# A change to a kernel

A Trainium2 kernel in Tile for eight cores. Each change is traced through the code before it is run; then its result is given, and at the end why.

## The inputs

From the reference program:

~~~python
kernel_name = 'mk_flamingo_gated_d1_seqx_r8_808dc8'
~~~

The reference program's inputs, by name, type and shape, before any split over the cores:

~~~text
x: bfloat16 [2, 512, 128]
ctx_1024: bfloat16 [2, 32, 128]
g_xattn: bfloat16 [1]
g_ffn: bfloat16 [1]
L0_xattn_Wq: bfloat16 [128, 128]
L0_xattn_bq: bfloat16 [128]
L0_xattn_Wk: bfloat16 [128, 128]
L0_xattn_bk: bfloat16 [128]
L0_xattn_Wv: bfloat16 [128, 128]
L0_xattn_bv: bfloat16 [128]
L0_xattn_Wo: bfloat16 [128, 128]
L0_ffn_Wg: bfloat16 [8, 128]
L0_ffn_W1: bfloat16 [8, 128, 512]
L0_ffn_b1: bfloat16 [8, 512]
L0_ffn_W2: bfloat16 [8, 512, 128]
L0_ffn_b2: bfloat16 [8, 128]
~~~

## The kernel

This version passes the check below.

~~~python
import numpy as np
import ml_dtypes
from concourse import mybir
import concourse.bass as bass
BF = mybir.dt.bfloat16
F32 = mybir.dt.float32
ACT = mybir.ActivationFunctionType
ALU = mybir.AluOpType
AX = mybir.AxisListType
def input_shard_spec():
    return {
        "x": (("core_a",), ("core_b", "hbm"), None),
        "ctx_1024": (("core_a",), None, None),
    }
def _consts():
    ident = np.eye(128, dtype=np.float32)
    p = np.arange(128)[:, None]
    h = np.arange(16)[None, :]
    mask = (p // 8 == h).astype(np.float32)
    emask = np.stack([(h == 4 * j + p // 32) for j in range(4)], axis=1).astype(np.float32)
    return np.concatenate([ident, mask, emask.reshape(128, 64)], axis=1).astype(ml_dtypes.bfloat16)
def kernel(tc, ins, outs):
    nc = tc.nc
    out = outs[0]
    x, ctx = ins["x"], ins["ctx_1024"]
    Wq, Wk, Wv, Wo = (ins["L0_xattn_" + n] for n in ("Wq", "Wk", "Wv", "Wo"))
    bq, bk, bv = (ins["L0_xattn_" + n] for n in ("bq", "bk", "bv"))
    Wg, W1, b1, W2, b2 = (ins["L0_ffn_" + n] for n in ("Wg", "W1", "b1", "W2", "b2"))
    cdram = nc.inline_tensor(_consts(), name="kconsts")
    with tc.sbuf_pool(name="sb", bufs=1) as sb, tc.psum_pool(name="ps", bufs=1) as ps:
        def S(shape, dt, name):
            return sb.tile(shape, dt, name=name)
        x_sb = S([128, 128], BF, "x_sb")
        ctx_sb = S([32, 128], BF, "ctx_sb")
        wk_sb, wq_sb, wv_sb, wo_sb = (S([128, 128], BF, n) for n in ("wk_sb", "wq_sb", "wv_sb", "wo_sb"))
        cst = S([128, 208], BF, "cst")
        brow = S([1, 384], BF, "brow")
        grow = S([1, 2], BF, "grow")
        wg_sb = S([8, 128], BF, "wg_sb")
        b1_sb = S([8, 512], BF, "b1_sb")
        b2_sb = S([8, 128], BF, "b2_sb")
        w1_sb = S([128, 8, 512], BF, "w1_sb")
        w2_sb = S([128, 8, 4, 128], BF, "w2_sb")
        nc.sync.dma_start(out=ctx_sb[:], in_=ctx[0])
        nc.scalar.dma_start(out=x_sb[:], in_=x[0])
        nc.sync.dma_start(out=wk_sb[:], in_=Wk[:, :])
        nc.scalar.dma_start(out=cst[:], in_=cdram[:, :])
        nc.sync.dma_start(out=wq_sb[:], in_=Wq[:, :])
        nc.gpsimd.dma_start(out=brow[:, 0:128], in_=bk[None, :])
        nc.gpsimd.dma_start(out=brow[:, 128:256], in_=bq[None, :])
        nc.sync.dma_start(out=wv_sb[:], in_=Wv[:, :])
        nc.sync.dma_start(out=wo_sb[:], in_=Wo[:, :])
        nc.gpsimd.dma_start(out=brow[:, 256:384], in_=bv[None, :])
        nc.gpsimd.dma_start(out=grow[:, 0:1], in_=ins["g_xattn"][None, :])
        nc.gpsimd.dma_start(out=grow[:, 1:2], in_=ins["g_ffn"][None, :])
        nc.gpsimd.dma_start(out=b1_sb[:], in_=b1[:, :])
        nc.gpsimd.dma_start(out=wg_sb[:], in_=Wg[:, :])
        nc.gpsimd.dma_start(out=b2_sb[:], in_=b2[:, :])
        for e in range(0, 8, 4):
            nc.sync.dma_start(out=w1_sb[:, e:e + 4, :], in_=W1[e:e + 4].rearrange("e h i -> h e i"))
        for e in range(0, 8, 4):
            nc.sync.dma_start(out=w2_sb[:, e:e + 4], in_=W2[e:e + 4].rearrange("e (p c) h -> p e c h", c=4))
        ident = cst[:, 0:128]
        mask16 = cst[:, 128:144]
        emask = cst[:, 144:208].rearrange("p (j h) -> p j h", j=4)
        ones = S([1, 128], BF, "ones")
        nc.vector.memset(ones[:], 1.0)
        eps = S([128, 1], F32, "eps")
        nc.vector.memset(eps[:], 1e-5)
        mhalf = S([128, 1], F32, "mhalf")
        nc.vector.memset(mhalf[:], -0.5)
        E16 = S([16, 16, 32], BF, "E16")
        nc.gpsimd.tensor_copy(E16[:], cst[0:16, 0:16].unsqueeze(2).to_broadcast([16, 16, 32]))
        E16f = E16[:].rearrange("p h m -> p (h m)")
        nc.scalar.preload_act_table_set("exp_and_others")
        def rstd(var_ap, name):
            v = S([128, 1], F32, name + "v")
            nc.vector.tensor_scalar(v[:], var_ap, 1e-5, None, op0=ALU.add)
            r = S([128, 1], F32, name + "r")
            nc.gpsimd.tensor_tensor(r[:], v[:], mhalf[:], op=ALU.pow)
            return r
        def bank(n, dt, name):
            return ps.tile([128, 512 if dt == F32 else 1024], dt, name=name, offset=2048 * n)
        tA = bank(0, BF, "tA")
        tB = bank(4, BF, "tB")
        m1 = bank(1, F32, "m1")
        nc.tensor.transpose(tA[:, 0:32], ctx_sb[:], ident[0:32, 0:32])
        nc.tensor.transpose(tA[:, 128:256], wk_sb[:], ident)
        ctxT = S([128, 32], BF, "ctxT")
        nc.vector.tensor_copy(ctxT[:], tA[:, 0:32])
        wkT = S([128, 128], BF, "wkT")
        nc.scalar.copy(wkT[:], tA[:, 128:256])
        nc.tensor.transpose(tA[:, 256:384], wq_sb[:], ident)
        wqT = S([128, 128], BF, "wqT")
        nc.scalar.copy(wqT[:], tA[:, 256:384])
        kt = m1[:, 0:32]
        nc.tensor.matmul(kt, brow[:, 0:128], ones[:, 0:32], start=True, stop=False)
        nc.tensor.matmul(kt, wkT[:], ctxT[:], start=False, stop=True)
        ktb = S([128, 32], BF, "ktb")
        nc.scalar.copy(ktb[:], kt)
        KB = S([128, 16, 32], BF, "KB")
        nc.vector.tensor_tensor(KB[:], ktb[:].unsqueeze(1).to_broadcast([128, 16, 32]),
                                mask16.unsqueeze(2).to_broadcast([128, 16, 32]), op=ALU.mult)
        st1 = S([128, 6], F32, "st1")
        nc.vector.bn_stats(st1[:], x_sb[:])
        mv1 = S([128, 2], F32, "mv1")
        nc.vector.bn_aggr(mv1[:], st1[:])
        r1 = rstd(mv1[:, 1:2], "l1")
        xn = S([128, 128], BF, "xn")
        nc.vector.tensor_scalar(xn[:], x_sb[:], mv1[:, 0:1], r1[:], op0=ALU.subtract, op1=ALU.mult)
        nc.tensor.transpose(tB[:, 0:128], xn[:], ident)
        xnT = S([128, 128], BF, "xnT")
        nc.vector.tensor_copy(xnT[:], tB[:, 0:128])
        qp = m1[:, 256:384]
        nc.tensor.matmul(qp, brow[:, 128:256], ones[:], start=True, stop=False)
        nc.tensor.matmul(qp, wqT[:], xnT[:], start=False, stop=True)
        qT = S([128, 128], BF, "qT")
        nc.vector.tensor_copy(qT[:], qp)
        sc = ps.tile([128, 16, 32], F32, name="sc", offset=4096)
        KBf = KB[:].rearrange("p h m -> p (h m)")
        nc.tensor.matmul(sc[:].rearrange("p h m -> p (h m)"), qT[:], KBf, start=True, stop=True)
        nmax = S([128, 16], BF, "nmax")
        nc.vector.tensor_reduce(nmax[:], sc[:], AX.X, ALU.max, negate=True)
        sT = bank(3, F32, "sT")
        for j in range(4):
            nc.tensor.matmul(sT[:, 128 * j:128 * j + 128], KBf[:, 128 * j:128 * j + 128], qT[:],
                             start=(j == 0), stop=False, skip_group_check=True)
        nc.tensor.transpose(tB[0:16, 512:640], nmax[:], ident)
        nmT = S([16, 128], BF, "nmT")
        nc.vector.tensor_copy(nmT[:], tB[0:16, 512:640])
        for j in range(4):
            nc.tensor.matmul(sT[:, 128 * j:128 * j + 128], E16f[:, 128 * j:128 * j + 128], nmT[:],
                             start=False, stop=(j == 3), skip_group_check=True)
        pT = S([128, 512], BF, "pT")
        nc.scalar.activation(pT[:], sT[:], ACT.Exp, scale=8 ** -0.5)
        nc.tensor.transpose(tA[:, 384:512], wv_sb[:], ident)
        wvT = S([128, 128], BF, "wvT")
        nc.scalar.copy(wvT[:], tA[:, 384:512])
        ctxT4 = S([128, 4, 32], BF, "ctxT4")
        nc.gpsimd.tensor_copy(ctxT4[:], ctxT[:].unsqueeze(1).to_broadcast([128, 4, 32]))
        v4 = m1[:, 128:256]
        nc.tensor.matmul(v4, ones[:], brow[:, 256:384], start=True, stop=False, skip_group_check=True)
        nc.tensor.matmul(v4, ctxT4[:].rearrange("p j m -> p (j m)"), wvT[:], start=False, stop=True, skip_group_check=True)
        v4b = S([128, 128], BF, "v4b")
        nc.scalar.copy(v4b[:], v4)
        VBE = S([128, 4, 144], BF, "VBE")
        nc.gpsimd.tensor_copy(VBE[:, :, 128:144], emask)
        for j in range(4):
            nc.vector.tensor_tensor(VBE[:, j, 0:128].rearrange("p (h d) -> p h d", h=16),
                                    v4b[:].rearrange("p (h d) -> p h d", h=16),
                                    emask[:, j].unsqueeze(2).to_broadcast([128, 16, 8]), op=ALU.mult)
        gps = m1[:, 384:386]
        nc.tensor.matmul(gps, ones[:], grow[:], start=True, stop=True)
        tg = S([128, 2], F32, "tg")
        nc.scalar.activation(tg[:], gps, ACT.Tanh)
        wop = tA[:, 512:640]
        nc.tensor.transpose(wop, wo_sb[:], ident)
        woT = S([128, 128], BF, "woT")
        nc.vector.tensor_scalar(woT[:], wop, tg[:, 0:1], None, op0=ALU.mult)
        nc.tensor.transpose(tA[:, 640:648], wg_sb[:], ident[0:8, 0:8])
        wgT = S([128, 8], BF, "wgT")
        nc.vector.tensor_copy(wgT[:], tA[:, 640:648])
        av = ps.tile([128, 144], F32, name="av", offset=5 * 2048)
        for j in range(4):
            nc.tensor.matmul(av[:], pT[:, 128 * j:128 * j + 128], VBE[:, j], start=(j == 0), stop=(j == 3))
        rs = S([128, 16], F32, "rs")
        nc.vector.reciprocal(rs[:], av[:, 128:144])
        o_n = S([128, 128], BF, "o_n")
        nc.vector.tensor_tensor(o_n[:].rearrange("p (h d) -> p h d", h=16),
                                av[:, 0:128].rearrange("p (h d) -> p h d", h=16),
                                rs[:].unsqueeze(2).to_broadcast([128, 16, 8]), op=ALU.mult)
        nc.tensor.transpose(tB[:, 128:256], o_n[:], ident)
        oT = S([128, 128], BF, "oT")
        nc.vector.tensor_copy(oT[:], tB[:, 128:256])
        x2 = bank(6, F32, "x2")
        nc.tensor.matmul(x2[:, 0:128], ident, x_sb[:], start=True, stop=False)
        nc.tensor.matmul(x2[:, 0:128], oT[:], woT[:], start=False, stop=True)
        st2 = S([128, 6], F32, "st2")
        nc.vector.bn_stats(st2[:], x2[:, 0:128])
        mv2 = S([128, 2], F32, "mv2")
        nc.vector.bn_aggr(mv2[:], st2[:])
        r2 = rstd(mv2[:, 1:2], "l2")
        xm = S([128, 128], BF, "xm")
        nc.vector.tensor_scalar(xm[:], x2[:, 0:128], mv2[:, 0:1], r2[:], op0=ALU.subtract, op1=ALU.mult)
        nc.tensor.transpose(tB[:, 256:384], xm[:], ident)
        xmT = S([128, 128], BF, "xmT")
        nc.vector.tensor_copy(xmT[:], tB[:, 256:384])
        x2s = S([128, 128], F32, "x2s")
        nc.scalar.copy(x2s[:], x2[:, 0:128])
        lgp = x2[:, 128:136]
        nc.tensor.matmul(lgp, xmT[:], wgT[:], start=True, stop=True, skip_group_check=True)
        lg = S([128, 8], F32, "lg")
        nc.vector.tensor_copy(lg[:], lgp)
        top = S([128, 8], F32, "top")
        nc.vector.max(top[:], lg[:])
        dl = S([128, 1], F32, "dl")
        nc.vector.tensor_tensor(dl[:], top[:, 0:1], top[:, 1:2], op=ALU.subtract)
        th = S([128, 1], F32, "th")
        nc.scalar.activation(th[:], dl[:], ACT.Tanh, scale=0.5)
        wab = S([128, 2], F32, "wab")
        nc.vector.tensor_scalar(wab[:, 0:1], th[:], 0.5, 0.5, op0=ALU.mult, op1=ALU.add)
        nc.vector.tensor_scalar(wab[:, 1:2], th[:], -0.5, 0.5, op0=ALU.mult, op1=ALU.add)
        nc.vector.tensor_scalar(wab[:], wab[:], tg[:, 1:2], None, op0=ALU.mult)
        big = S([128, 8], F32, "big")
        g1 = S([128, 8], F32, "g1")
        nc.vector.tensor_scalar(g1[:], lg[:], top[:, 0:1], wab[:, 0:1], op0=ALU.is_equal, op1=ALU.mult)
        g2 = S([128, 8], F32, "g2")
        nc.vector.tensor_scalar(g2[:], lg[:], top[:, 1:2], wab[:, 1:2], op0=ALU.is_equal, op1=ALU.mult)
        G = S([128, 8], F32, "G")
        nc.vector.tensor_tensor(G[:], g1[:], g2[:], op=ALU.add)
        Gb = S([128, 8], BF, "Gb")
        nc.vector.tensor_copy(Gb[:], G[:])
        nc.tensor.transpose(tB[0:8, 384:512], Gb[:], ident)
        GT = S([8, 128], BF, "GT")
        nc.vector.tensor_copy(GT[:], tB[0:8, 384:512])
        gb = x2[:, 256:384]
        nc.tensor.matmul(gb, GT[:], b2_sb[:], start=True, stop=True, skip_group_check=True)
        acc = S([128, 128], F32, "acc0")
        nc.vector.tensor_tensor(acc[:], gb, x2s[:], op=ALU.add)
        mine = S([128, 128], BF, "mine")
        b1v = b1_sb[:].rearrange("e (p c) -> e p c", c=4)
        for e in range(8):
            hp = bank((7, 0, 2, 3, 5)[e % 5], F32, "hp%d" % e)
            w1v = w1_sb[:, e, :].rearrange("k (p c) -> k p c", c=4)
            ind = ident[0:8, e:e + 1].to_broadcast([8, 128])
            for c in range(4):
                nc.tensor.matmul(hp[:, 128 * c:128 * c + 128], b1v[:, :, c], ind,
                                 start=(c == 0), stop=False, skip_group_check=True)
            for c in range(4):
                nc.tensor.matmul(hp[:, 128 * c:128 * c + 128], w1v[:, :, c], xmT[:],
                                 start=False, stop=(c == 3), skip_group_check=True)
            hT = sb.tile([128, 512], BF, name="hT", tag="hT", bufs=3)
            nc.scalar.activation(hT[:], hp[:], ACT.Gelu)
            op = ps.tile([128, 128], F32, name="op%d" % e, offset=2048 * (1, 4)[e % 2])[:]
            for c in range(4):
                nc.tensor.matmul(op, hT[:, 128 * c:128 * c + 128], w2_sb[:, e, c],
                                 start=(c == 0), stop=(c == 3), skip_group_check=True)
            nacc = mine if e == 7 else sb.tile([128, 128], F32, name="acc", tag="acc", bufs=2)
            nc.vector.scalar_tensor_tensor(nacc[:], op, G[:, e:e + 1], acc[:], op0=ALU.mult, op1=ALU.add)
            acc = nacc
        every = S([128, 1024], BF, "every")
        with tc.collective(replica_groups=[list(range(8))], shared_outs=[every[:]], sems=1) as cc:
            (recv,) = cc.sems
            n = cc.remote_dma_broadcast_einops(every[:], mine[:], remote_sem=recv,
                                               repeat="R (a b) f -> S (R a) (b f)", sizes={"b": 8})
            cc.wait_inc(recv, n, acquire=[every[:]])
        of = out[:, :, :].flatten().rearrange("(p f) -> p f", p=128)
        nc.sync.dma_start(out=of, in_=every[:])
~~~

## The check

Each version is built for the chip and then run in the instruction-level simulator with its race detector on. The run must end, and the outputs must be finite and agree with the reference within bounds. A version can fail by a data race, a semaphore race, a deadlock, NaN or inf, wrong values, a read of memory that it has not written, or a refusal by the build. The simulator fills memory that was never written with NaN and refuses most reads of bytes that still belong to an earlier tile. Tile gives a tile its slot at its first write; tiles of one tag take their slots in the order in which the code first writes them, while other ready work may be reordered; a deadlock over slots is found when the kernel is built.

## Change 1, to the kernel above

~~~diff
--- before.py
+++ after.py
@@ -4,21 +4,16 @@
 import concourse.bass as bass
 BF = mybir.dt.bfloat16
 F32 = mybir.dt.float32
+U32 = mybir.dt.uint32
 ACT = mybir.ActivationFunctionType
 ALU = mybir.AluOpType
 AX = mybir.AxisListType
+ENG = mybir.EngineType
 def input_shard_spec():
     return {
         "x": (("core_a",), ("core_b", "hbm"), None),
         "ctx_1024": (("core_a",), None, None),
     }
-def _consts():
-    ident = np.eye(128, dtype=np.float32)
-    p = np.arange(128)[:, None]
-    h = np.arange(16)[None, :]
-    mask = (p // 8 == h).astype(np.float32)
-    emask = np.stack([(h == 4 * j + p // 32) for j in range(4)], axis=1).astype(np.float32)
-    return np.concatenate([ident, mask, emask.reshape(128, 64)], axis=1).astype(ml_dtypes.bfloat16)
 def kernel(tc, ins, outs):
     nc = tc.nc
     out = outs[0]
@@ -26,219 +21,308 @@
     Wq, Wk, Wv, Wo = (ins["L0_xattn_" + n] for n in ("Wq", "Wk", "Wv", "Wo"))
     bq, bk, bv = (ins["L0_xattn_" + n] for n in ("bq", "bk", "bv"))
     Wg, W1, b1, W2, b2 = (ins["L0_ffn_" + n] for n in ("Wg", "W1", "b1", "W2", "b2"))
-    cdram = nc.inline_tensor(_consts(), name="kconsts")
-    with tc.sbuf_pool(name="sb", bufs=1) as sb, tc.psum_pool(name="ps", bufs=1) as ps:
+    V, A, P, T, SY = nc.vector, nc.scalar, nc.gpsimd, nc.tensor, nc.sync
+    with tc.sbuf_pool(name="sb", bufs=1) as sb, tc.psum_pool(name="ps", bufs=1) as ps, \
+            tc.manual_schedule(engines={ENG.PE, ENG.Activation, ENG.DVE, ENG.Pool, ENG.SP}):
         def S(shape, dt, name):
             return sb.tile(shape, dt, name=name)
+        def bank(n, dt, name):
+            return ps.tile([128, 512 if dt == F32 else 1024], dt, name=name, offset=2048 * n)
+        def mm(o, l, r, start, stop):
+            return T.matmul(o, l, r, start=start, stop=stop, skip_group_check=True)
         x_sb = S([128, 128], BF, "x_sb")
-        ctx_sb = S([32, 128], BF, "ctx_sb")
+        ctx_sb = S([128, 128], BF, "ctx_sb")
         wk_sb, wq_sb, wv_sb, wo_sb = (S([128, 128], BF, n) for n in ("wk_sb", "wq_sb", "wv_sb", "wo_sb"))
-        cst = S([128, 208], BF, "cst")
-        brow = S([1, 384], BF, "brow")
-        grow = S([1, 2], BF, "grow")
-        wg_sb = S([8, 128], BF, "wg_sb")
-        b1_sb = S([8, 512], BF, "b1_sb")
-        b2_sb = S([8, 128], BF, "b2_sb")
+        BR = S([128, 512], BF, "BR")
+        wg_sb = S([128, 128], BF, "wg_sb")
+        b2_sb = S([128, 128], BF, "b2_sb")
         w1_sb = S([128, 8, 512], BF, "w1_sb")
         w2_sb = S([128, 8, 4, 128], BF, "w2_sb")
-        nc.sync.dma_start(out=ctx_sb[:], in_=ctx[0])
-        nc.scalar.dma_start(out=x_sb[:], in_=x[0])
-        nc.sync.dma_start(out=wk_sb[:], in_=Wk[:, :])
-        nc.scalar.dma_start(out=cst[:], in_=cdram[:, :])
-        nc.sync.dma_start(out=wq_sb[:], in_=Wq[:, :])
-        nc.gpsimd.dma_start(out=brow[:, 0:128], in_=bk[None, :])
-        nc.gpsimd.dma_start(out=brow[:, 128:256], in_=bq[None, :])
-        nc.sync.dma_start(out=wv_sb[:], in_=Wv[:, :])
-        nc.sync.dma_start(out=wo_sb[:], in_=Wo[:, :])
-        nc.gpsimd.dma_start(out=brow[:, 256:384], in_=bv[None, :])
-        nc.gpsimd.dma_start(out=grow[:, 0:1], in_=ins["g_xattn"][None, :])
-        nc.gpsimd.dma_start(out=grow[:, 1:2], in_=ins["g_ffn"][None, :])
-        nc.gpsimd.dma_start(out=b1_sb[:], in_=b1[:, :])
-        nc.gpsimd.dma_start(out=wg_sb[:], in_=Wg[:, :])
-        nc.gpsimd.dma_start(out=b2_sb[:], in_=b2[:, :])
-        for e in range(0, 8, 4):
-            nc.sync.dma_start(out=w1_sb[:, e:e + 4, :], in_=W1[e:e + 4].rearrange("e h i -> h e i"))
-        for e in range(0, 8, 4):
-            nc.sync.dma_start(out=w2_sb[:, e:e + 4], in_=W2[e:e + 4].rearrange("e (p c) h -> p e c h", c=4))
-        ident = cst[:, 0:128]
-        mask16 = cst[:, 128:144]
-        emask = cst[:, 144:208].rearrange("p (j h) -> p j h", j=4)
-        ones = S([1, 128], BF, "ones")
-        nc.vector.memset(ones[:], 1.0)
+        dummy = S([128, 512], BF, "dummy")
+        ident = S([128, 128], BF, "ident")
+        cent = S([128, 128], BF, "cent")
+        V.memset(dummy[:], 0.0)
+        V.memset(ctx_sb[:], 0.0)
+        V.memset(BR[:], 0.0)
+        V.memset(wg_sb[:], 0.0)
+        V.memset(b2_sb[:], 0.0)
+        SY.dma_start(out=x_sb[:], in_=x[0])
+        A.dma_start(out=ctx_sb[0:32, :], in_=ctx[0])
+        SY.dma_start(out=wk_sb[:], in_=Wk[:, :])
+        A.dma_start(out=wq_sb[:], in_=Wq[:, :])
+        SY.dma_start(out=wv_sb[:], in_=Wv[:, :])
+        A.dma_start(out=BR[0:8, :], in_=b1[:, :])
+        SY.dma_start(out=wo_sb[:], in_=Wo[:, :])
+        A.preload_act_table_set("natural_log_exp_and_others")
+        for e in range(0, 8, 2):
+            SY.dma_start(out=w1_sb[:, e:e + 2, :], in_=W1[e:e + 2].rearrange("e h i -> h e i"))
+        for e in range(0, 8, 2):
+            SY.dma_start(out=w2_sb[:, e:e + 2], in_=W2[e:e + 2].rearrange("e (p c) h -> p e c h", c=4))
+        P.memset(ident[:], 0.0)
+        P.affine_select(out=ident[:], in_=ident[:], compare_op=ALU.not_equal, fill=1.0, base=0,
+                        pattern=[[-1, 128]], channel_multiplier=1)
+        P.dma_start(out=BR[10:11, 0:128], in_=bk[None, :])
+        P.dma_start(out=BR[11:12, 0:128], in_=bq[None, :])
+        P.dma_start(out=BR[9:10, 0:1], in_=ins["g_xattn"][None, :])
+        P.dma_start(out=BR[9:10, 1:2], in_=ins["g_ffn"][None, :])
+        P.dma_start(out=BR[8:9, 0:128], in_=bv[None, :])
+        mask16 = S([128, 16], BF, "mask16")
+        P.memset(mask16[:], 1.0)
+        P.affine_select(out=mask16[:], in_=mask16[:], compare_op=ALU.is_ge, fill=0.0, base=0,
+                        pattern=[[-8, 16]], channel_multiplier=1)
+        P.affine_select(out=mask16[:], in_=mask16[:], compare_op=ALU.is_ge, fill=0.0, base=7,
+                        pattern=[[8, 16]], channel_multiplier=-1)
+        kmask = S([128, 16, 32], BF, "kmask")
+        P.tensor_copy(kmask[:], mask16[:].unsqueeze(2).to_broadcast([128, 16, 32]))
+        P.dma_start(out=wg_sb[0:8, :], in_=Wg[:, :])
+        P.dma_start(out=b2_sb[0:8, :], in_=b2[:, :])
+        em = S([128, 4, 16], BF, "em")
+        P.memset(em[:], 1.0)
+        P.affine_select(out=em[:], in_=em[:], compare_op=ALU.is_ge, fill=0.0, base=0,
+                        pattern=[[128, 4], [-32, 16]], channel_multiplier=1)
+        P.affine_select(out=em[:], in_=em[:], compare_op=ALU.is_ge, fill=0.0, base=31,
+                        pattern=[[-128, 4], [32, 16]], channel_multiplier=-1)
+        E16 = S([128, 16, 32], BF, "E16")
+        P.tensor_copy(E16[:], ident[:, 0:16].unsqueeze(2).to_broadcast([128, 16, 32]))
+        E16f = E16[:].rearrange("p h m -> p (h m)")
+        ef = S([128, 4, 16, 8], BF, "ef")
+        for j in range(4):
+            P.tensor_copy(ef[:, j], em[:, j].unsqueeze(2).to_broadcast([128, 16, 8]))
+        iota = S([128, 8], F32, "iota")
+        P.iota(iota[:], pattern=[[1, 8]], base=0, channel_multiplier=0, allow_small_or_imprecise_dtypes=True)
+        nmA = S([128, 128], BF, "nmA")
+        nmB = S([128, 128], BF, "nmB")
+        V.memset(nmA[:], 0.0)
+        V.memset(nmB[:], 0.0)
+        ones = S([128, 128], BF, "ones")
+        V.memset(ones[:], 1.0)
         eps = S([128, 1], F32, "eps")
-        nc.vector.memset(eps[:], 1e-5)
-        mhalf = S([128, 1], F32, "mhalf")
-        nc.vector.memset(mhalf[:], -0.5)
-        E16 = S([16, 16, 32], BF, "E16")
-        nc.gpsimd.tensor_copy(E16[:], cst[0:16, 0:16].unsqueeze(2).to_broadcast([16, 16, 32]))
-        E16f = E16[:].rearrange("p h m -> p (h m)")
-        nc.scalar.preload_act_table_set("exp_and_others")
-        def rstd(var_ap, name):
-            v = S([128, 1], F32, name + "v")
-            nc.vector.tensor_scalar(v[:], var_ap, 1e-5, None, op0=ALU.add)
-            r = S([128, 1], F32, name + "r")
-            nc.gpsimd.tensor_tensor(r[:], v[:], mhalf[:], op=ALU.pow)
-            return r
-        def bank(n, dt, name):
-            return ps.tile([128, 512 if dt == F32 else 1024], dt, name=name, offset=2048 * n)
-        tA = bank(0, BF, "tA")
-        tB = bank(4, BF, "tB")
-        m1 = bank(1, F32, "m1")
-        nc.tensor.transpose(tA[:, 0:32], ctx_sb[:], ident[0:32, 0:32])
-        nc.tensor.transpose(tA[:, 128:256], wk_sb[:], ident)
+        V.memset(eps[:], 1e-5)
+        Gb = S([128, 128], BF, "Gb")
+        V.memset(Gb[:], 0.0)
+        hp = {}
+        hp[2] = bank(7, F32, "hp2")
+        def warm(k, n=512):
+            for _ in range(k):
+                mm(hp[2][:, 0:n], dummy[:, 0:128], dummy[:, 0:n], True, True)
+        def sel(r, n):
+            return ident[:, r:r + 1].to_broadcast([128, n])
+        b1v = BR[:].rearrange("e (p c) -> e p c", c=4)
+        def prefill(e):
+            for c in range(4):
+                mm(hp[e][:, 128 * c:128 * c + 128], b1v[:, :, c], sel(e, 128), c == 0, False)
+        warm(4)
+        st1 = S([128, 6], F32, "st1")
+        V.bn_stats(st1[:], x_sb[:])
+        mv1 = S([128, 2], F32, "mv1")
+        V.bn_aggr(mv1[:], st1[:])
+        xc = S([128, 128], BF, "xc")
+        V.tensor_scalar(xc[:], x_sb[:], mv1[:, 0:1], None, op0=ALU.subtract)
+        t0 = bank(0, BF, "t0")
+        T.transpose(t0[:, 0:128], ctx_sb[:], ident[:])
+        T.transpose(t0[:, 128:256], wk_sb[:], ident[:])
         ctxT = S([128, 32], BF, "ctxT")
-        nc.vector.tensor_copy(ctxT[:], tA[:, 0:32])
         wkT = S([128, 128], BF, "wkT")
-        nc.scalar.copy(wkT[:], tA[:, 128:256])
-        nc.tensor.transpose(tA[:, 256:384], wq_sb[:], ident)
+        A.copy(wkT[:], t0[:, 128:256])
+        V.tensor_copy(ctxT[:], t0[:, 0:32])
+        ln1 = S([128, 1], F32, "ln1")
+        r1 = S([128, 1], F32, "r1")
+        A.activation(ln1[:], mv1[:, 1:2], ACT.Ln, bias=eps[:])
+        A.activation(r1[:], ln1[:], ACT.Exp, scale=-0.5)
+        t1 = bank(1, BF, "t1")
+        T.transpose(t1[:, 0:128], wq_sb[:], ident[:])
+        t3 = bank(3, BF, "t3")
+        T.transpose(t3[:, 0:128], xc[:], ident[:])
         wqT = S([128, 128], BF, "wqT")
-        nc.scalar.copy(wqT[:], tA[:, 256:384])
-        kt = m1[:, 0:32]
-        nc.tensor.matmul(kt, brow[:, 0:128], ones[:, 0:32], start=True, stop=False)
-        nc.tensor.matmul(kt, wkT[:], ctxT[:], start=False, stop=True)
+        A.copy(wqT[:], t1[:, 0:128])
+        xcT = S([128, 128], BF, "xcT")
+        V.tensor_copy(xcT[:], t3[:, 0:128])
+        kt = bank(2, F32, "kt")
+        mm(kt[:, 0:32], wkT[:], ctxT[:], True, False)
+        mm(kt[:, 0:32], BR[:, 0:128], sel(10, 32), False, True)
         ktb = S([128, 32], BF, "ktb")
-        nc.scalar.copy(ktb[:], kt)
+        V.tensor_copy(ktb[:], kt[:, 0:32])
+        dg1 = S([128, 128], BF, "dg1")
+        V.tensor_scalar(dg1[:], ident[:], r1[:], None, op0=ALU.mult)
         KB = S([128, 16, 32], BF, "KB")
-        nc.vector.tensor_tensor(KB[:], ktb[:].unsqueeze(1).to_broadcast([128, 16, 32]),
-                                mask16.unsqueeze(2).to_broadcast([128, 16, 32]), op=ALU.mult)
-        st1 = S([128, 6], F32, "st1")
-        nc.vector.bn_stats(st1[:], x_sb[:])
-        mv1 = S([128, 2], F32, "mv1")
-        nc.vector.bn_aggr(mv1[:], st1[:])
-        r1 = rstd(mv1[:, 1:2], "l1")
-        xn = S([128, 128], BF, "xn")
-        nc.vector.tensor_scalar(xn[:], x_sb[:], mv1[:, 0:1], r1[:], op0=ALU.subtract, op1=ALU.mult)
-        nc.tensor.transpose(tB[:, 0:128], xn[:], ident)
-        xnT = S([128, 128], BF, "xnT")
-        nc.vector.tensor_copy(xnT[:], tB[:, 0:128])
-        qp = m1[:, 256:384]
-        nc.tensor.matmul(qp, brow[:, 128:256], ones[:], start=True, stop=False)
-        nc.tensor.matmul(qp, wqT[:], xnT[:], start=False, stop=True)
+        V.tensor_tensor(KB[:], ktb[:].unsqueeze(1).to_broadcast([128, 16, 32]), kmask[:], op=ALU.mult)
+        KBf = KB[:].rearrange("p h m -> p (h m)")
+        rb = bank(4, F32, "rb")
+        mm(rb[:, 0:128], ones[:], dg1[:], True, True)
+        q0 = bank(0, F32, "q0")
+        mm(q0[:, 0:128], wqT[:], xcT[:], True, True)
+        rbs = S([128, 128], F32, "rbs")
+        A.copy(rbs[:], rb[:, 0:128])
+        bqp = bank(1, F32, "bqp")
+        mm(bqp[:, 0:128], BR[:, 0:128], sel(11, 128), True, True)
+        bqb = S([128, 128], BF, "bqb")
+        A.copy(bqb[:], bqp[:, 0:128])
         qT = S([128, 128], BF, "qT")
-        nc.vector.tensor_copy(qT[:], qp)
-        sc = ps.tile([128, 16, 32], F32, name="sc", offset=4096)
-        KBf = KB[:].rearrange("p h m -> p (h m)")
-        nc.tensor.matmul(sc[:].rearrange("p h m -> p (h m)"), qT[:], KBf, start=True, stop=True)
-        nmax = S([128, 16], BF, "nmax")
-        nc.vector.tensor_reduce(nmax[:], sc[:], AX.X, ALU.max, negate=True)
-        sT = bank(3, F32, "sT")
+        V.tensor_tensor(qT[:], q0[:, 0:128], rbs[:], op=ALU.mult)
+        sA, sB = bank(2, F32, "sA"), bank(3, F32, "sB")
+        sTA, sTB = bank(1, F32, "sTA"), bank(0, F32, "sTB")
+        mm(sA[:, 0:256], bqb[:], KBf[:, 0:256], True, False)
+        mm(sB[:, 0:256], bqb[:], KBf[:, 256:512], True, False)
+        mm(sA[:, 0:256], qT[:], KBf[:, 0:256], False, True)
+        mm(sB[:, 0:256], qT[:], KBf[:, 256:512], False, True)
+        V.tensor_reduce(nmA[:, 0:8], sA[:, 0:256].rearrange("p (h m) -> p h m", h=8), AX.X, ALU.max, negate=True)
+        V.tensor_reduce(nmB[:, 8:16], sB[:, 0:256].rearrange("p (h m) -> p h m", h=8), AX.X, ALU.max, negate=True)
+        for s, o in ((sTA, 0), (sTB, 2)):
+            for j in range(2):
+                k = KBf[:, 128 * (o + j):128 * (o + j) + 128]
+                mm(s[:, 128 * j:128 * j + 128], k, bqb[:], j == 0, False)
+                mm(s[:, 128 * j:128 * j + 128], k, qT[:], False, False)
+        nt = bank(4, BF, "nt")
+        pT = S([128, 512], BF, "pT")
+        nmTs = []
+        for i, (nm, s) in enumerate(((nmA, sTA), (nmB, sTB))):
+            T.transpose(nt[:, 128 * i:128 * i + 128], nm[:], ident[:])
+            nmT = S([128, 128], BF, "nmT%d" % i)
+            A.copy(nmT[:], nt[:, 128 * i:128 * i + 128])
+            for j in range(2):
+                mm(s[:, 128 * j:128 * j + 128], E16f[:, 256 * i + 128 * j:256 * i + 128 * j + 128], nmT[:],
+                   False, j == 1)
+        A.activation(pT[:, 0:256], sTA[:, 0:256], ACT.Exp, scale=8 ** -0.5)
+        A.activation(pT[:, 256:512], sTB[:, 0:256], ACT.Exp, scale=8 ** -0.5)
+        t5 = bank(5, BF, "t5")
+        T.transpose(t5[:, 0:128], wv_sb[:], ident[:])
+        T.transpose(t5[:, 128:256], wg_sb[:], ident[:])
+        wvT = S([128, 128], BF, "wvT")
+        V.tensor_copy(wvT[:], t5[:, 0:128])
+        wgT = S([128, 8], BF, "wgT")
+        V.tensor_copy(wgT[:], t5[:, 128:136])
+        ctxT4 = S([128, 4, 32], BF, "ctxT4")
+        P.tensor_copy(ctxT4[:], ctxT[:].unsqueeze(1).to_broadcast([128, 4, 32]))
+        v4 = bank(6, F32, "v4")
+        mm(v4[:, 0:128], ctxT4[:].rearrange("p j m -> p (j m)"), wvT[:], True, False)
+        mm(v4[:, 0:128], sel(8, 128), BR[:, 0:128], False, True)
+        mm(v4[:, 128:130], sel(9, 128), BR[:, 0:2], False, True)
+        v4b = S([128, 128], BF, "v4b")
+        V.tensor_copy(v4b[:], v4[:, 0:128])
+        tg = S([128, 2], F32, "tg")
+        A.activation(tg[:], v4[:, 128:130], ACT.Exp, scale=2.0)
+        V.tensor_scalar(tg[:], tg[:], 1e30, 1.0, op0=ALU.min, op1=ALU.add)
+        V.reciprocal(tg[:], tg[:])
+        V.tensor_scalar(tg[:], tg[:], -2.0, 1.0, op0=ALU.mult, op1=ALU.add)
+        hg = S([128, 2], F32, "hg")
+        V.tensor_scalar(hg[:, 0:1], tg[:, 1:2], 0.5, None, op0=ALU.mult)
+        V.tensor_scalar(hg[:, 1:2], tg[:, 1:2], -0.5, None, op0=ALU.mult)
+        VB = S([128, 4, 128], BF, "VB")
+        V.tensor_tensor(VB[:], v4b[:].unsqueeze(1).to_broadcast([128, 4, 128]),
+                        ef[:].rearrange("p j h d -> p j (h d)"), op=ALU.mult)
+        V.tensor_scalar(cent[:], ident[:], -1.0 / 128, None, op0=ALU.add)
+        wop = bank(5, F32, "wop")
+        mm(wop[:, 0:128], wo_sb[:], cent[:], True, True)
+        mm(wop[:, 128:256], wo_sb[:], ident[:], False, True)
+        woT = S([128, 256], BF, "woT")
+        V.tensor_scalar(woT[:], wop[:, 0:256], tg[:, 0:1], None, op0=ALU.mult)
+        xtp = bank(6, BF, "xtp")
+        T.transpose(xtp[:, 0:128], x_sb[:], ident[:])
+        xT = S([128, 128], BF, "xT")
+        V.tensor_copy(xT[:], xtp[:, 0:128])
+        smp, otp = bank(2, F32, "smp"), bank(3, F32, "otp")
         for j in range(4):
-            nc.tensor.matmul(sT[:, 128 * j:128 * j + 128], KBf[:, 128 * j:128 * j + 128], qT[:],
-                             start=(j == 0), stop=False, skip_group_check=True)
-        nc.tensor.transpose(tB[0:16, 512:640], nmax[:], ident)
-        nmT = S([16, 128], BF, "nmT")
-        nc.vector.tensor_copy(nmT[:], tB[0:16, 512:640])
+            mm(smp[:, 0:128], ef[:, j].rearrange("p h d -> p (h d)"), pT[:, 128 * j:128 * j + 128], j == 0, j == 3)
         for j in range(4):
-            nc.tensor.matmul(sT[:, 128 * j:128 * j + 128], E16f[:, 128 * j:128 * j + 128], nmT[:],
-                             start=False, stop=(j == 3), skip_group_check=True)
-        pT = S([128, 512], BF, "pT")
-        nc.scalar.activation(pT[:], sT[:], ACT.Exp, scale=8 ** -0.5)
-        nc.tensor.transpose(tA[:, 384:512], wv_sb[:], ident)
-        wvT = S([128, 128], BF, "wvT")
-        nc.scalar.copy(wvT[:], tA[:, 384:512])
-        ctxT4 = S([128, 4, 32], BF, "ctxT4")
-        nc.gpsimd.tensor_copy(ctxT4[:], ctxT[:].unsqueeze(1).to_broadcast([128, 4, 32]))
-        v4 = m1[:, 128:256]
-        nc.tensor.matmul(v4, ones[:], brow[:, 256:384], start=True, stop=False, skip_group_check=True)
-        nc.tensor.matmul(v4, ctxT4[:].rearrange("p j m -> p (j m)"), wvT[:], start=False, stop=True, skip_group_check=True)
-        v4b = S([128, 128], BF, "v4b")
-        nc.scalar.copy(v4b[:], v4)
-        VBE = S([128, 4, 144], BF, "VBE")
-        nc.gpsimd.tensor_copy(VBE[:, :, 128:144], emask)
-        for j in range(4):
-            nc.vector.tensor_tensor(VBE[:, j, 0:128].rearrange("p (h d) -> p h d", h=16),
-                                    v4b[:].rearrange("p (h d) -> p h d", h=16),
-                                    emask[:, j].unsqueeze(2).to_broadcast([128, 16, 8]), op=ALU.mult)
-        gps = m1[:, 384:386]
-        nc.tensor.matmul(gps, ones[:], grow[:], start=True, stop=True)
-        tg = S([128, 2], F32, "tg")
-        nc.scalar.activation(tg[:], gps, ACT.Tanh)
-        wop = tA[:, 512:640]
-        nc.tensor.transpose(wop, wo_sb[:], ident)
-        woT = S([128, 128], BF, "woT")
-        nc.vector.tensor_scalar(woT[:], wop, tg[:, 0:1], None, op0=ALU.mult)
-        nc.tensor.transpose(tA[:, 640:648], wg_sb[:], ident[0:8, 0:8])
-        wgT = S([128, 8], BF, "wgT")
-        nc.vector.tensor_copy(wgT[:], tA[:, 640:648])
-        av = ps.tile([128, 144], F32, name="av", offset=5 * 2048)
-        for j in range(4):
-            nc.tensor.matmul(av[:], pT[:, 128 * j:128 * j + 128], VBE[:, j], start=(j == 0), stop=(j == 3))
-        rs = S([128, 16], F32, "rs")
-        nc.vector.reciprocal(rs[:], av[:, 128:144])
-        o_n = S([128, 128], BF, "o_n")
-        nc.vector.tensor_tensor(o_n[:].rearrange("p (h d) -> p h d", h=16),
-                                av[:, 0:128].rearrange("p (h d) -> p h d", h=16),
-                                rs[:].unsqueeze(2).to_broadcast([128, 16, 8]), op=ALU.mult)
-        nc.tensor.transpose(tB[:, 128:256], o_n[:], ident)
+            mm(otp[:, 0:128], VB[:, j], pT[:, 128 * j:128 * j + 128], j == 0, j == 3)
+        lsm = S([128, 128], F32, "lsm")
+        A.activation(lsm[:], smp[:, 0:128], ACT.Ln)
+        rsm = S([128, 128], F32, "rsm")
+        A.activation(rsm[:], lsm[:], ACT.Exp, scale=-1.0)
+        x2 = bank(4, F32, "x2")
+        mm(x2[:, 0:128], xT[:], cent[:], True, False)
+        mm(x2[:, 128:256], xT[:], ident[:], False, False)
         oT = S([128, 128], BF, "oT")
-        nc.vector.tensor_copy(oT[:], tB[:, 128:256])
-        x2 = bank(6, F32, "x2")
-        nc.tensor.matmul(x2[:, 0:128], ident, x_sb[:], start=True, stop=False)
-        nc.tensor.matmul(x2[:, 0:128], oT[:], woT[:], start=False, stop=True)
-        st2 = S([128, 6], F32, "st2")
-        nc.vector.bn_stats(st2[:], x2[:, 0:128])
-        mv2 = S([128, 2], F32, "mv2")
-        nc.vector.bn_aggr(mv2[:], st2[:])
-        r2 = rstd(mv2[:, 1:2], "l2")
-        xm = S([128, 128], BF, "xm")
-        nc.vector.tensor_scalar(xm[:], x2[:, 0:128], mv2[:, 0:1], r2[:], op0=ALU.subtract, op1=ALU.mult)
-        nc.tensor.transpose(tB[:, 256:384], xm[:], ident)
+        V.tensor_tensor(oT[:], otp[:, 0:128], rsm[:], op=ALU.mult)
+        mm(x2[:, 0:256], oT[:], woT[:], False, True)
+        sq = S([128, 128], F32, "sq")
+        ss = S([128, 1], F32, "ss")
+        A.activation(sq[:], x2[:, 0:128], ACT.Square, accum_out=ss[:])
+        ln2 = S([128, 1], F32, "ln2")
+        r2 = S([128, 1], F32, "r2")
+        A.activation(ln2[:], ss[:], ACT.Ln, scale=1.0 / 128, bias=eps[:])
+        A.activation(r2[:], ln2[:], ACT.Exp, scale=-0.5)
+        A.preload_act_table_set("gelu_and_others")
+        x2c = S([128, 128], BF, "x2c")
+        V.tensor_copy(x2c[:], x2[:, 0:128])
+        dg2 = S([128, 128], BF, "dg2")
+        V.tensor_scalar(dg2[:], ident[:], r2[:], None, op0=ALU.mult)
+        xmp = bank(1, F32, "xmp")
+        mm(xmp[:, 0:128], x2c[:], dg2[:], True, True)
         xmT = S([128, 128], BF, "xmT")
-        nc.vector.tensor_copy(xmT[:], tB[:, 256:384])
+        V.tensor_copy(xmT[:], xmp[:, 0:128])
         x2s = S([128, 128], F32, "x2s")
-        nc.scalar.copy(x2s[:], x2[:, 0:128])
-        lgp = x2[:, 128:136]
-        nc.tensor.matmul(lgp, xmT[:], wgT[:], start=True, stop=True, skip_group_check=True)
+        V.tensor_copy(x2s[:], x2[:, 128:256])
+        hbank = (5, 6, 7, 0, 2, 3, 5, 6)
+        for e in range(6):
+            if e != 2:
+                hp[e] = bank(hbank[e], F32, "hp%d" % e)
+            prefill(e)
+        hT = {}
+        def up(e):
+            w1v = w1_sb[:, e, :].rearrange("k (p c) -> k p c", c=4)
+            for c in range(4):
+                mm(hp[e][:, 128 * c:128 * c + 128], w1v[:, :, c], xmT[:], False, c == 3)
+            hT[e] = S([128, 512], BF, "hT%d" % e)
+            A.activation(hT[e][:], hp[e][:], ACT.Gelu)
+        acc = [x2s]
+        mine = S([128, 128], BF, "mine")
+        def down(e, o):
+            for c in range(4):
+                mm(o, hT[e][:, 128 * c:128 * c + 128], w2_sb[:, e, c], c == 0, c == 3)
+            na = mine if e == 7 else S([128, 128], F32, "acc%d" % e)
+            V.scalar_tensor_tensor(na[:], o, G[:, e:e + 1], acc[0][:], op0=ALU.mult, op1=ALU.add)
+            acc[0] = na
+        up(0)
+        lgp = bank(1, F32, "lgp")
+        mm(lgp[:, 0:8], xmT[:], wgT[:], True, True)
+        up(1)
         lg = S([128, 8], F32, "lg")
-        nc.vector.tensor_copy(lg[:], lgp)
+        V.tensor_copy(lg[:], lgp[:, 0:8])
         top = S([128, 8], F32, "top")
-        nc.vector.max(top[:], lg[:])
+        V.max(top[:], lg[:])
         dl = S([128, 1], F32, "dl")
-        nc.vector.tensor_tensor(dl[:], top[:, 0:1], top[:, 1:2], op=ALU.subtract)
+        V.tensor_tensor(dl[:], top[:, 0:1], top[:, 1:2], op=ALU.subtract)
         th = S([128, 1], F32, "th")
-        nc.scalar.activation(th[:], dl[:], ACT.Tanh, scale=0.5)
+        A.activation(th[:], dl[:], ACT.Tanh, scale=0.5)
+        idx = S([128, 8], U32, "idx")
+        V.max_index(idx[:], top[:], lg[:])
+        idf = S([128, 2], F32, "idf")
+        V.tensor_copy(idf[:], idx[:, 0:2])
         wab = S([128, 2], F32, "wab")
-        nc.vector.tensor_scalar(wab[:, 0:1], th[:], 0.5, 0.5, op0=ALU.mult, op1=ALU.add)
-        nc.vector.tensor_scalar(wab[:, 1:2], th[:], -0.5, 0.5, op0=ALU.mult, op1=ALU.add)
-        nc.vector.tensor_scalar(wab[:], wab[:], tg[:, 1:2], None, op0=ALU.mult)
-        big = S([128, 8], F32, "big")
+        V.tensor_scalar(wab[:, 0:1], th[:], hg[:, 0:1], hg[:, 0:1], op0=ALU.mult, op1=ALU.add)
+        V.tensor_scalar(wab[:, 1:2], th[:], hg[:, 1:2], hg[:, 0:1], op0=ALU.mult, op1=ALU.add)
         g1 = S([128, 8], F32, "g1")
-        nc.vector.tensor_scalar(g1[:], lg[:], top[:, 0:1], wab[:, 0:1], op0=ALU.is_equal, op1=ALU.mult)
+        V.tensor_scalar(g1[:], iota[:], idf[:, 0:1], wab[:, 0:1], op0=ALU.is_equal, op1=ALU.mult)
         g2 = S([128, 8], F32, "g2")
-        nc.vector.tensor_scalar(g2[:], lg[:], top[:, 1:2], wab[:, 1:2], op0=ALU.is_equal, op1=ALU.mult)
+        V.tensor_scalar(g2[:], iota[:], idf[:, 1:2], wab[:, 1:2], op0=ALU.is_equal, op1=ALU.mult)
         G = S([128, 8], F32, "G")
-        nc.vector.tensor_tensor(G[:], g1[:], g2[:], op=ALU.add)
-        Gb = S([128, 8], BF, "Gb")
-        nc.vector.tensor_copy(Gb[:], G[:])
-        nc.tensor.transpose(tB[0:8, 384:512], Gb[:], ident)
-        GT = S([8, 128], BF, "GT")
-        nc.vector.tensor_copy(GT[:], tB[0:8, 384:512])
-        gb = x2[:, 256:384]
-        nc.tensor.matmul(gb, GT[:], b2_sb[:], start=True, stop=True, skip_group_check=True)
-        acc = S([128, 128], F32, "acc0")
-        nc.vector.tensor_tensor(acc[:], gb, x2s[:], op=ALU.add)
-        mine = S([128, 128], BF, "mine")
-        b1v = b1_sb[:].rearrange("e (p c) -> e p c", c=4)
+        V.tensor_tensor(G[:], g1[:], g2[:], op=ALU.add)
+        V.tensor_copy(Gb[:, 0:8], G[:])
+        for e in range(2, 6):
+            up(e)
+        gtp = bank(4, BF, "gtp")
+        T.transpose(gtp[:, 0:128], Gb[:], ident[:])
+        GT = S([128, 128], BF, "GT")
+        V.tensor_copy(GT[:], gtp[:, 0:128])
+        o = [bank(1, F32, "oa"), None]
         for e in range(8):
-            hp = bank((7, 0, 2, 3, 5)[e % 5], F32, "hp%d" % e)
-            w1v = w1_sb[:, e, :].rearrange("k (p c) -> k p c", c=4)
-            ind = ident[0:8, e:e + 1].to_broadcast([8, 128])
-            for c in range(4):
-                nc.tensor.matmul(hp[:, 128 * c:128 * c + 128], b1v[:, :, c], ind,
-                                 start=(c == 0), stop=False, skip_group_check=True)
-            for c in range(4):
-                nc.tensor.matmul(hp[:, 128 * c:128 * c + 128], w1v[:, :, c], xmT[:],
-                                 start=False, stop=(c == 3), skip_group_check=True)
-            hT = sb.tile([128, 512], BF, name="hT", tag="hT", bufs=3)
-            nc.scalar.activation(hT[:], hp[:], ACT.Gelu)
-            op = ps.tile([128, 128], F32, name="op%d" % e, offset=2048 * (1, 4)[e % 2])[:]
-            for c in range(4):
-                nc.tensor.matmul(op, hT[:, 128 * c:128 * c + 128], w2_sb[:, e, c],
-                                 start=(c == 0), stop=(c == 3), skip_group_check=True)
-            nacc = mine if e == 7 else sb.tile([128, 128], F32, name="acc", tag="acc", bufs=2)
-            nc.vector.scalar_tensor_tensor(nacc[:], op, G[:, e:e + 1], acc[:], op0=ALU.mult, op1=ALU.add)
-            acc = nacc
-        every = S([128, 1024], BF, "every")
+            if e in (0, 1):
+                hp[6 + e] = bank(hbank[6 + e], F32, "hp%d" % (6 + e))
+                prefill(6 + e)
+                up(6 + e)
+            if e == 0:
+                gb = bank(4, F32, "gb")
+                mm(gb[:, 0:128], GT[:], b2_sb[:], True, True)
+                na = S([128, 128], F32, "accb")
+                V.tensor_tensor(na[:], gb[:, 0:128], acc[0][:], op=ALU.add)
+                acc[0] = na
+                down(0, o[0][:, 0:128])
+                o[1] = bank(4, F32, "ob")
+            else:
+                down(e, o[e % 2][:, 128 * (e // 2):128 * (e // 2) + 128])
+    with tc.sbuf_pool(name="sb2", bufs=1) as sb:
+        every = sb.tile([128, 1024], BF, name="every")
         with tc.collective(replica_groups=[list(range(8))], shared_outs=[every[:]], sems=1) as cc:
             (recv,) = cc.sems
             n = cc.remote_dma_broadcast_einops(every[:], mine[:], remote_sem=recv,
~~~

### Trace

1. Hunks in order.
   - Imports: U32 and ENG appear; `_consts` and the inline tensor go.
   - Pools: `tc.manual_schedule` over five engines joins the `with`.
   - Loads: biases and gates gather in `BR` [128,512]; ctx, Wg and b2 are zero-padded to 128 rows; masks are built on GpSimd.
   - Attention: the two score halves use banks 2/3 and 1/0, and normalisation comes after the value product.
   - Second norm: centring goes into `cent`; `x2` [.., 0:256] is in bank 4.
   - Experts: eight `hp` tiles are partly prefilled; outputs go to `oa` (bank 1) and `ob` (bank 4).
   - Tail: `every` moves to a new pool `sb2`, after `sb` has closed.

2. Are the generated constants right? `affine_select` keeps the input where base + p·multiplier + pattern compares true.
   - `ident`: p − i ≠ 0 keeps 0, otherwise 1.
   - `mask16`: p − 8h ≥ 0 and 7 − p + 8h ≥ 0, so h = p//8.
   - `em`: p + 128j − 32h lies in 0..31, so h = 4j + p//32, which equals the removed table.
   - All are written whole by `P.memset` first.

3. Unwritten bytes in the padded tiles? `V.memset(BR[:], 0.0)` covers all rows before the DMAs fill rows 0:8 (b1), 8 (bv), 9 (gates), 10 (bk) and 11 (bq). `ctx_sb`, `wg_sb`, `b2_sb`, `nmA`, `nmB` and `Gb` are memset in the same way. Overlapping writes are tracked on the tiles, so each DMA follows its memset. No NaN reaches a 128-row contraction.

4. Row selection. `sel(r, n)` is column r of `ident` broadcast, so `mm(kt[:, 0:32], BR[:, 0:128], sel(10, 32), ...)` gives BR[10, m] = bk[m]. In `v4` the selector is stationary and gives BR[8, n] = bv; `BR[:, 0:2]` with row 9 gives the two gates. The prefill gives b1[e, 4m+c], agreeing with the `w1v` split.

5. Accumulation bits. The Trainium skill's PSUM page says a starting matmul clears the bits, not the data, over the whole 2 KiB bank in the written quadrants, and a non-starting matmul overwrites where the bit is clear.
   - `v4[:, 128:130]` with start False follows the start on columns 0:128: overwrite.
   - `wop[:, 128:256]`: likewise.
   - `x2[:, 128:256]` overwrites, then `mm(x2[:, 0:256], ...)` adds to both halves.
   - `sTA`: j=0 starts and accumulates qT; j=1 overwrites columns 128:256 and accumulates; the E16 matmuls add. `sTB` is the same.
   - `hp2`: the warm matmuls leave bits set, but `prefill(2)` starts at c=0 and clears them.

6. Do several outputs in `oa` destroy one another? Trips 0, 2, 4, 6 use columns 0, 128, 256, 384; `ob` does so for 1, 3, 5, 7. Each start at c=0 clears bits of finished sums only, and the bytes stay. A PE write beside a VectorE read of the same bank would collide, but they share one tile, and Tile serialises two engines on one bank within a tensor.

7. With program order fixed per engine, could a bank's new tile wait on a later read of its old one?
   - Bank 0: t0, q0, sTB, hp3.
   - Bank 1: t1, bqp, sTA, xmp, lgp, oa.
   - Bank 2: kt, sA, smp, hp4.
   - Bank 3: t3, sB, otp, hp5.
   - Bank 4: rb, nt, x2, gtp, gb, ob.
   - Bank 5: t5, wop, hp0, hp6.
   - Bank 6: v4, xtp, hp1, hp7.
   - Bank 7: hp2.

   The tight cases: lgp is read by `V.tensor_copy(lg[:], lgp[:, 0:8])` before `down(0)`; gb's reader precedes ob's first write; hp0's Gelu is in `up(0)`, before `prefill(6)`; the `x2s` copy precedes gtp. Every last read precedes the next first write in the code, so program order gives no cycle.

8. Attention arithmetic. `rb` is the column sum of diag(r1), so rb[m, n] = r1[n] and qT = q0·r1; the bias enters through `bqb`. E16 selects head rows; nmA fills heads 0–7 and nmB 8–15, matching the halves. `smp` sums each head's 32 keys in each of its 8 rows; `Ln` then `Exp(scale=-1.0)` gives the reciprocal of a sum near or above 1.

9. Second norm. `cent` holds 127/128 and −1/128, both exact in bfloat16. Its product with Wo and x gives centred rows, so `ss`/128 is the variance. `xmp` = x2cᵀ·diag(r2) is the normalised transpose. Rounding r2 scales a token uniformly and hardly disturbs ordering. The extra roundings are bfloat16-sized; a routing flip at a near tie is possible, not shown.

10. Gates. tanh(g) = 1 − 2/(exp(2g)+1), clamped at 1e30. `wab` is tg/2·(1±th). `max_index` positions compared with `iota` select the same experts when logits differ. VectorE instructions read at most one PSUM tensor: `qT`, `oT`, `accb` and `down` each pair PSUM with SBUF. GpSimd touches SBUF only.

11. The tail: `mine` is read by `remote_dma_broadcast_einops` after pool `sb` closed. Could `every` overlay it? `every` takes 2048 bytes per partition. If `sb2` starts at the old base in allocation order, it spans x_sb, ctx_sb, four weights (1536 bytes) and part of `BR`, far from `mine`, behind the 8 KiB `w1_sb` and `w2_sb`.

12. Do late readers of `mine` keep it alive? Releases depend on all accessors, so the broadcast would count. If a new pool waited for the whole old pool, that wait would include the broadcast and close a cycle; if the builder rejects handles from closed pools, the build stops. The printed lines decide neither. Overlap with old tiles is an ordinary slot dependency of `every` through `shared_outs`, so peers' writes wait for it.

13. Weighing: arithmetic, bits and bank lifetimes all close. The riskiest new access is the read of `mine[:]` outside its pool; release after all accessors closes it, supported by the lack of overlap in step 11. The forecast is a pass, with the remaining doubt on a build refusal there.

Verdict before the run: it passes the check (chance of passing: 64 in 100).

### Result

The version deadlocked.

~~~text
concourse.bass_interp.DeadlockException: Deadlock detected!
Core 0, ins I-504, BassTilePoolBoundary (release boundary of pool sb) from kernel.py::25 deadlocked waiting for instruction I-512, InstRemoteDMABroadcastHostgenTriggerAnt from kernel.py::328 to complete in instruction I-504
Core 0, ins I-505, BassTilePoolBoundary (alloc boundary of pool sb2) from kernel.py::324 deadlocked waiting for instruction I-504, BassTilePoolBoundary (release boundary of pool sb) from kernel.py::25 to complete in instruction I-505
Core 0, ins I-510, InstRemoteDMABroadcastHostgenTriggerAnt from kernel.py::326 deadlocked waiting for instruction I-505, BassTilePoolBoundary (alloc boundary of pool sb2) from kernel.py::324 to complete in instruction I-510
Core 0, ins I-512, InstRemoteDMABroadcastHostgenTriggerAnt from kernel.py::328 deadlocked waiting for instruction I-510, InstRemoteDMABroadcastHostgenTriggerAnt from kernel.py::326 to complete in instruction I-512
Core 0, ins I-512, InstRemoteDMABroadcastHostgenTriggerAnt from kernel.py::328 deadlocked waiting for instruction I-505, BassTilePoolBoundary (alloc boundary of pool sb2) from kernel.py::324 to complete in instruction I-512
Core 0, ins I-513, InstRemoteWaitInc from kernel.py::330 deadlocked waiting for instruction I-512, InstRemoteDMABroadcastHostgenTriggerAnt from kernel.py::328 to complete in instruction I-513
Core 0, ins I-513, InstRemoteWaitInc from kernel.py::330 deadlocked waiting for instruction I-505, BassTilePoolBoundary (alloc boundary of pool sb2) from kernel.py::324 to complete in instruction I-513
Core 0, ins I-513, InstRemoteWaitInc from kernel.py::330 deadlocked waiting for instruction I-510, InstRemoteDMABroadcastHostgenTriggerAnt from kernel.py::326 to start in instruction I-5
~~~

## Trying a fix

Step 12's conditional cycle is the fault: I-504 releases `sb`, which holds `mine`, only after broadcast trigger I-512; I-512 waits for I-510 and I-505; I-505, allocating `sb2`, waits for I-504. The printed message is cut at I-513. `mine` needs a pool outliving both; only it is used late.

~~~diff
--- before.py
+++ after.py
@@ -16,4 +16,7 @@
     }
 def kernel(tc, ins, outs):
+    with tc.sbuf_pool(name="so", bufs=1) as so:
+        body(tc, ins, outs, so)
+def body(tc, ins, outs, so):
     nc = tc.nc
     out = outs[0]
@@ -267,5 +270,5 @@
             A.activation(hT[e][:], hp[e][:], ACT.Gelu)
         acc = [x2s]
-        mine = S([128, 128], BF, "mine")
+        mine = so.tile([128, 128], BF, name="mine")
         def down(e, o):
             for c in range(4):
~~~

Pool `so` opens before `sb` and closes after `sb2`, so the release of `sb` no longer depends on the broadcast, and the order stays nested. The extra 256 bytes per partition fit easily. The collective remains outside the manual schedule. The remaining risk is a fault that the deadlock hid, such as wrong values from the rounded norms and routing, or a race in the fixed engine order; the trace found none. Chance of passing: 82 in 100.

The patched version passed the check.

The run confirms that keeping `mine` in `so` removes the cycle, and the outputs agree; the patched version was not run on a chip. The patch cures the fault for the check and keeps all the change set out to do, the manual schedule and `sb2` included. "The extra 256 bytes per partition" are not extra: `mine` moves them from `sb` to `so`. Allocating `every` in `so` as well is untested.

## Why change 1 failed

The message shows the rule at work: the release boundary of `sb` waits for the late use of its tile `mine`, and the alloc boundary of `sb2`, opened after `sb` closed, waits for that release. Where the new pool waits for the old one in this way, no instruction may use tiles of both, and no use of an old tile may wait for an instruction that uses a new one. The first kernel kept `mine` and `every` in one open pool, so no boundary lay between them and the broadcast.

On a chip. The build stops while the instructions are being ordered, so no program exists and nothing reaches a chip.

The trace in hindsight. Step 12 wrote the cycle down, then set it aside with "The printed lines decide neither" and assumed "an ordinary slot dependency". Step 13 used "release after all accessors" as the closing line, yet that release is one half of the cycle.

Step 11 asked only whether the bytes of `every` and `mine` overlap, while the edges in the message join whole pools. Step 13 also placed the remaining doubt wrongly: it feared a refusal of the handle `mine`, and the message reports a cycle of waits.

That pool boundaries are instructions with waits shows in the message. The possible reuse by `sb2` of space freed by `sb`, which step 11 itself considered, made such a wait the natural thing to test.

Step 7 claimed no cycle for PSUM banks only, and the printed part of the message names none there. The patched version passed, so the deadlock hid no second fault that the check finds.

To carry over. When a change closes one SBUF pool and opens another, check whether any instruction that uses a tile of the new pool also reads or writes a tile of the closed one, or must come before an instruction that does. In this run that operand made the old pool's release and the new pool's allocation wait on each other; the message's edges name the pools, not the addresses of single tiles.
